# A change to a kernel

A Trainium2 kernel in raw Bass. Each change is traced through the code before it is run; then its result is given, and at the end why.

## The inputs

The reference program's inputs, by name, type and shape:

~~~text
x: float32 [2, 2048, 512]
ctx_2048: float32 [2, 77, 1024]
mask_BxS2_ik0: int32 [2, 77]
L0_attn_Wq: float32 [512, 512]
L0_attn_Wkv_short: float32 [512, 1024]
L0_attn_Wkv_long: float32 [512, 1024]
L0_attn_Wo: float32 [512, 512]
L0_attn_mix_weight: float32 []
L0_attn_decay_factor: float32 []
L0_xattn_b: float32 [1]
L0_ffn_w_gate: float32 [1408, 512]
L0_ffn_w_up: float32 [1408, 512]
L0_ffn_w_down: float32 [512, 1408]
~~~

## The kernel

This version passes the check below. Parts that the changes do not touch are left out, as marked.

~~~python
from contextlib import ExitStack
import concourse.bass as bass
from concourse import mybir
F32 = mybir.dt.float32
F16 = mybir.dt.float16
I32 = mybir.dt.int32
U32 = mybir.dt.uint32
ALU = mybir.AluOpType
ACT = mybir.ActivationFunctionType
AX = mybir.AxisListType
P = 128
B, L, H = 2, 2048, 512
# ... lines 13 to 16 left out
class Rises:
    def __init__(self, sem, per_pass, step=1, credit=0):
        self.sem, self.per_pass, self.step, self.credit = sem, per_pass, step, credit
    def at(self, n, k):
        return n * (self.per_pass * self.step) + (self.credit * self.per_pass + k) * self.step
    def before(self, n, k):
        return self.at(n, k) - self.per_pass * self.step
def wait_apart(eng, rises, value, passed):
    eng.wait_ge(rises.sem, value)
    eng.sem_inc(passed, 1)
def give_credit(pool, counts):
    for s in counts:
        if s.credit:
            pool.sem_inc(s.sem, s.credit * s.per_pass * s.step)
FF = 1408
FT = FF // P
# ... lines 33 to 36 left out
class Quantiser:
# ... lines 38 to 42 left out
    def __call__(self, n, src, dst, width, done):
        nc, dve, sig = self.nc, self.dve, self.links
        blocks = width // FP4
        amax, scale, inv, m = self.scratch
        by16 = lambda ap: ap.rearrange("p (b e) -> p b e", e=FP4)
        wide = lambda ap: ap[:, 0:blocks].unsqueeze(2).to_broadcast([P, blocks, FP4])
# ... lines 49 to 53 left out
        link(nc.vector.tensor_reduce(amax[:, 0:blocks], by16(src), AX.X, ALU.max, apply_absolute_value=True))
        link(nc.vector.tensor_scalar(scale[:, 0:blocks], amax[:, 0:blocks], 1.0 / 6.0, 1e-12, ALU.mult, ALU.max))
        link(nc.vector.reciprocal(inv[:, 0:blocks], scale[:, 0:blocks]))
# ... lines 57 to 59 left out
        link(nc.vector.tensor_tensor(t, t, m, ALU.add))
        link(nc.vector.tensor_tensor(t, t, m, ALU.subtract))
        last = nc.vector.tensor_tensor(by16(dst), by16(t), wide(scale), ALU.mult)
        last.then_inc(done.sem, 1)
def prepare(nc, mix_weight, decay_factor, gates, kinkA, kinkB, pos_scr, first_loads):
    with ExitStack() as ctx:
        sb = lambda name, shape, dt: ctx.enter_context(nc.sbuf_tensor(name, shape, dt))
        sem = lambda name: ctx.enter_context(nc.semaphore(name))
        dist_i = sb("dist_int", [P, 2, P], I32)
        dist = sb("dist", [P, 2, P], F32)
        pos_i = sb("pos_int", [1, L], I32)
        pos = sb("pos", [1, 2, L], F32)
        pos16 = sb("pos_parts", [1, 8, L], F16)
        gate_in, gate_exp, counted = sem("c_gate_in"), sem("c_gate_exp"), sem("c_counted")
        linked, parts_done, stored = sem("c_linked"), sem("c_parts_done"), sem("c_stored")
        block = ctx.enter_context(nc.Block())
        @block.sync
        def _(sp):
# ... lines 78 to 82 left out
            sp.dma_start(pos_scr.rearrange("(o r) n -> o r n", o=1), pos16[:, :, :]).then_inc(stored, 16)
            sp.wait_ge(stored, 16)
        @block.gpsimd
        def _(pool):
            nc.gpsimd.iota(dist_i[:, 0, :], pattern=[[1, P]], base=0, channel_multiplier=-1).then_inc(counted, 1)
            nc.gpsimd.iota(dist_i[:, 1, :], pattern=[[-1, P]], base=0, channel_multiplier=1).then_inc(counted, 1)
            nc.gpsimd.iota(pos_i[:, :], pattern=[[1, L]], base=0, channel_multiplier=0).then_inc(counted, 1)
# ... lines 90 to 94 left out
        def _(dve):
# ... lines 96 to 103 left out
            link(nc.vector.tensor_scalar(gates[:, 4:5], gates[:, 3:4], -1.0, 1.0, ALU.mult, ALU.add))
            link(nc.vector.tensor_scalar(gates[:, 5:6], gates[:, 1:2], -1.0, 1.0, ALU.mult, ALU.add))
            link(nc.vector.tensor_scalar(gates[:, 6:7], gates[:, 5:6], -2.0, None, ALU.mult))
            dve.wait_ge(counted, 3)
# ... lines 108 to 122 left out
NG = L // GROUP
TG = GROUP // P
QKT = 3 * H // P
# ... lines 126 to 128 left out
DOWN_TILES = (6, FT - 6)
# ... lines 130 to 137 left out
def project(nc, x, w, weights, xg, x_in, qk_scr, v_scr, w_gate, w_up, w_down, wgu, wd_scr):
    with ExitStack() as ctx:
        sb = lambda name, shape, dt: ctx.enter_context(nc.sbuf_tensor(name, shape, dt))
        ps = lambda name, shape, dt: ctx.enter_context(nc.psum_tensor(name, shape, dt))
        sem = lambda name: ctx.enter_context(nc.semaphore(name))
# ... lines 143 to 162 left out
        passed = sem("p_passed")
# ... lines 164 to 170 left out
        copied = Rises(sem("p_copied"), KT, credit=1)
        copied_lo = Rises(sem("p_copied_lo"), KT, credit=1)
# ... lines 173 to 175 left out
        product = Rises(sem("p_product"), QKT + VT, credit=1)
        hi_done = Rises(sem("p_hi"), QKT)
        lo_done = Rises(sem("p_lo"), QKT)
        vs_done = Rises(sem("p_vs"), TG, credit=1)
        vl_done = Rises(sem("p_vl"), TG, credit=1)
        stored = [Rises(sem(f"p_stored{i}"), QKT // 4, 16, credit=1) for i in range(4)]
        v_stored = [Rises(sem(f"p_v_stored{i}"), 1, 16, credit=1) for i in range(2)]
# ... lines 183 to 185 left out
        w_turned = Rises(sem("w_turned"), JOBS, credit=1)
        w_copied = Rises(sem("w_copied"), JOBS)
        down_stored = Rises(sem("w_down_stored"), 1, 16, credit=1)
# ... lines 189 to 194 left out
        def jobs(n, u, left):
            first = u * DOWN_TILES[0]
            tiles = [(0, n, w_gate, 0, H), (1, n, w_up, 0, H), (2, n // 2, w_down, first, DOWN_TILES[u] * P)]
# ... lines 198 to 206 left out
        def bank_free(eng, n, j):
# ... lines 208 to 212 left out
            elif k < QKT:
# ... lines 214 to 219 left out
        def _(sp):
            def load_job(n, u, left, k):
                _, row, src, first, width = jobs(n, u, left)[k]
                if k >= 3 or not isinstance(n, int) or n > 0:
                    sp.wait_ge(quantised.sem, quantised.at(n, count_before(n) + k - 2))
                sp.dma_start(raw[:, k % 3, 0:width], src[bass.ds(row * P, P), first * P:first * P + width])\
                    .then_inc(raw_in[k % 3].sem, 16)
            def after_product(n, u, left, m):
                for k in range(len(jobs(n, u, left))):
                    if m == JOB_AT[k] + 2:
                        if k + 3 < len(jobs(n, u, left)):
                            load_job(n, u, left, k + 3)
                        elif left:
                            load_job(n + 1, 1 - u, 2, k % 3)
                    if k == 2 and m == JOB_AT[k] + JOB_TURN + 2:
                        sp.wait_ge(w_copied.sem, w_copied.at(n, count_before(n) + 3))
                        first, count = u * DOWN_TILES[0], DOWN_TILES[u]
                        sp.dma_start(wd_scr[:, first:first + count, bass.ds(n // 2 * P, P)], down_T[:, 0:count, :])\
# ... lines 238 to 240 left out
            def group(n, u, left):
# ... lines 242 to 244 left out
                for m in range(QKT):
                    sp.wait_ge(lo_done.sem, lo_done.at(n, m + 1))
                    sp.dma_start(qk_scr[m // KT, bass.ds(n // NG, 1), (m % KT) * P:(m % KT + 1) * P, :,
                                        bass.ds(n % NG, 1), :].rearrange("o p two u n -> (o p) (two u) n"),
                                 parts[:, m % 4, :, :]).then_inc(stored[m % 4].sem, 16)
# ... lines 250 to 256 left out
            for s in stored + v_stored:
# ... lines 258 to 260 left out
        def _(pool):
            give_credit(pool, [copied, copied_lo, product, vs_done, vl_done, w_turned, down_stored] + stored + v_stored)
# ... lines 263 to 275 left out
        def _(dve):
            def measure(n, u):
# ... lines 278 to 280 left out
                for t in range(TG):
                    wait_apart(dve, stat, stat.at(n, t + 1), passed)
# ... lines 283 to 329 left out
        def _(act):
# ... lines 331 to 337 left out
            def group(n, u, left):
                for m in range(QKT):
# ... lines 340 to 342 left out
                    s = stored[m % 4]
# ... lines 344 to 346 left out
                    for k, (kind, row, _, _, width) in enumerate(jobs(n, u, left)):
                        if m == JOB_AT[k] + JOB_TURN:
                            number = count_before(n) + k
                            wait_apart(act, w_turned, w_turned.at(n, number + 1), passed)
                            if kind == 2:
                                wait_apart(act, down_stored, down_stored.before(n, 1), passed)
                                dst = down_T[:, 0:width // P, :]
                            else:
                                dst = wgu[:, 0:KT, kind, bass.ds(row * P, P)]
                            nc.scalar.copy(dst, wt[:, 0:width].rearrange("p (c q) -> p c q", q=P)).then_inc(w_copied.sem, 1)
                if left:
                    copy_turned(n + 1, 1 - u)
                for t in range(TG):
                    j = QKT + 2 * t
                    act.wait_ge(product.sem, product.at(n, j + 1))
                    if t == 0:
                        act.wait_ge(v_stored[0].sem, v_stored[0].before(n, 1))
                    nc.scalar.activation(v_heads[:, 0, :, t, :], mm[:, j % 4, :].rearrange("p (h d) -> p h d", d=HD), ACT.Copy,
                                         scale=1.0 / UPSCALE).then_inc(vs_done.sem, 1)
            def split_weights(i):
                act.wait_ge(weights[i], 16)
                nc.scalar.activation(w_parts[:, 0, :, i * H:(i + 1) * H], w[:, :, i * H:(i + 1) * H], ACT.Copy, scale=UPSCALE)\
                    .then_inc(w_hi, 1)
            act.wait_ge(consts, 2)
            root(0)
            split_weights(0)
            copy_turned(0, 0)
            for i in range(1, 5):
                split_weights(i)
            over_groups(act, group)
        @block.tensor
        def _(pe):
            pe.wait_ge(consts, 2)
            def turn(n, u):
                pe.wait_ge(normed.sem, normed.at(n, TG))
                for c in range(KT):
                    pe.wait_ge(copied_lo.sem, copied_lo.at(n, c - 1) if c >= 2 else copied_lo.before(n, KT - 1 + c))
                    for t in range(TG):
                        last = nc.tensor.transpose(tp[:, c % 2, t * P:(t + 1) * P], xg[:, u, t, c * P:(c + 1) * P], ident[:, :])
                    last.then_inc(turned.sem, 1)
            def group(n, u, left):
                pe.wait_ge(copied_lo.sem, copied_lo.at(n, KT))
                for m in range(QKT):
                    pe.wait_ge(w_lo, m // KT + 1)
                    bank_free(pe, n, m)
                    for c in range(KT):
                        for a, b in PRODUCTS:
                            last = nc.tensor.matmul(mm[:, m % 4, :], w_parts[:, a, c, m * P:(m + 1) * P], xT[:, u, c, b, :],
                                                    start=c == 0 and a == b, stop=c == KT - 1 and a == 1)
                    last.then_inc(product.sem, 1)
                    for k, (_, _, _, _, width) in enumerate(jobs(n, u, left)):
                        if m == JOB_AT[k] + JOB_TURN:
                            number = count_before(n) + k
                            pe.wait_ge(quantised.sem, quantised.at(n, number + 1))
                            if number or not isinstance(n, int) or n > 0:
                                pe.wait_ge(w_copied.sem, w_copied.at(n, number))
                            for j in range(width // P):
                                last = nc.tensor.transpose(wt[:, j * P:(j + 1) * P], quant[:, k % 3, j * P:(j + 1) * P],
                                                           ident[:, :])
                            last.then_inc(w_turned.sem, 1)
                if left:
                    turn(n + 1, 1 - u)
                for t in range(TG):
                    for a in range(2):
                        j = QKT + 2 * t + a
                        pe.wait_ge(w_lo, 4 + a)
                        bank_free(pe, n, j)
                        for c in range(KT):
                            for i, k in PRODUCTS:
                                last = nc.tensor.matmul(mm[:, j % 4, :], xT[:, u, c, k, t * P:(t + 1) * P],
                                                        w_parts[:, i, c, (3 + a) * H:(4 + a) * H],
                                                        start=c == 0 and i == k, stop=c == KT - 1 and i == 1)
                        last.then_inc(product.sem, 1)
            turn(0, 0)
            over_groups(pe, group)
KB = L // P
NQ = L // BANK
CHUNKS = KB * NQ
UNITS = 4
PASSES = B * NH // 2
PBUF = 8
TURN = 7
PARTS3 = 3 * HD
NPOS = 6
# ... lines 431 to 446 stand in the diff
    k = (i - ASTEPS) % KB * NQ
    return (1 if i < ASTEPS else 2), list(range(k, k + NQ))
EARLY = (KB - ASTEPS) * NQ
ROW_LOADS = UNITS + 6 * UNITS // 2
def attend(nc, qk_scr, v_scr, gates, kinkA, kinkB, pos_scr, attn_scr):
    with ExitStack() as ctx:
        sb = lambda name, shape, dt: ctx.enter_context(nc.sbuf_tensor(name, shape, dt))
        ps = lambda name, shape, dt: ctx.enter_context(nc.psum_tensor(name, shape, dt))
        sem = lambda name: ctx.enter_context(nc.semaphore(name))
        q_op = [sb(f"q_operand{w}", [P, L], F16) for w in range(UNITS)]
        q_up = [sb(f"q_operand_above{w}", [P, L], F16) if w % 2 == 0 else None for w in range(UNITS)]
        k_op = [sb(f"k_operand{w}", [P, L], F16) for w in range(UNITS)]
        v_op = sb("v_operand", [P, UNITS, KB, HD], F32)
# ... lines 460 to 466 stand in the diff
        oT = sb("o_T", [P, 2, BANK], F32)
        sums = sb("sums_T", [P, BANK], F32)
        inv = sb("sums_inverse", [P, BANK], F32)
        o_w = sb("o_weighed", [P, 2, BANK], F32)
        o_mix = sb("o_mixed", [P, 2, BANK], F32)
        ident = sb("ident_f32", [P, P], F32)
        ident16 = sb("ident_f16", [P, P], F16)
        pa = ps("scores_qk", [P, 3, BANK], F32)
        pb = ps("scores_kq", [P, 2, BANK], F32)
        po = ps("outputs_T", [P, BANK], F32)
        pc = ps("sums", [P, BANK], F32)
        pt = ps("turned", [P, BANK], F32)
        consts = sem("a_consts")
        chain = sem("a_const_chain")
        rows = sem("a_rows")
        passed = sem("a_passed")
        opened = [Rises(sem(f"a_opened{w}"), 10 - 3 * (w % 2), 16) for w in range(UNITS)]
        maxrow = [Rises(sem(f"a_maxrow{w}"), 2 - w % 2, 16) for w in range(UNITS)]
        scoredA = Rises(sem("a_scored_qk"), UNITS * CHUNKS)
        maxed = Rises(sem("a_maxed"), UNITS * (CHUNKS + 1), credit=1)
        turned = Rises(sem("a_max_turned"), UNITS)
        roundm = Rises(sem("a_max_rounded"), UNITS)
        scoredB = Rises(sem("a_scored_kq"), UNITS * CHUNKS)
# ... lines 490 to 498 stand in the diff
        weighed = Rises(sem("a_weighed"), UNITS, credit=1)
        mixed = Rises(sem("a_mixed"), 2)
        stored = [Rises(sem(f"a_stored{p}"), NQ, 16, credit=1) for p in range(2)]
        block = ctx.enter_context(nc.Block())
        def after(w, n, last, steps=1):
            return (w + steps, n) if w + steps < UNITS else None if last else (w + steps - UNITS, n + 1)
        def unit_before(w, n, first):
            return (w - 1, n) if w > 0 else None if first else (UNITS - 1, n - 1)
        @block.sync
        def _(sp):
            def load(w, n):
                p, a = divmod(w, 2)
                head = n * 2 + p
                def scr(which, part):
                    return qk_scr[which, bass.ds(head // NH, 1), bass.ds(head % NH * HD, HD), part, :, :]\
                        .rearrange("o d u n -> (o d) (u n)")
                s = opened[w].sem
                for dst in (q_op[w], q_up[w]) if a == 0 else (q_op[w],):
                    for r, part in enumerate((0, 0, 1)):
                        sp.dma_start(dst[r * HD:(r + 1) * HD, :], scr(0, part)).then_inc(s, 16)
                for r, part in enumerate((0, 1, 0)):
                    sp.dma_start(k_op[w][r * HD:(r + 1) * HD, :], scr(1 + a, part)).then_inc(s, 16)
                if not isinstance(n, int) or n > 0:
                    sp.wait_ge(summed.sem, summed.before(n, (w + 1) * KB))
                sp.dma_start(v_op[:, w, :, :], v_scr[a, bass.ds(head, 1), :, :, :].rearrange("o p k d -> p (o k) d"))\
                    .then_inc(s, 16)
            def place_max(w, n):
                sp.wait_ge(roundm.sem, roundm.at(n, w + 1))
                for dst in (q_op[w], q_up[w]) if w % 2 == 0 else (q_op[w],):
                    sp.dma_start(dst[MROW:MROW + 1, :], maxT[:, w % 2, :]).then_inc(maxrow[w].sem, 16)
            def store(p, n):
                sp.wait_ge(mixed.sem, mixed.at(n, p + 1))
                for qt in range(NQ):
                    dst = attn_scr[bass.ds(n * 2 + p, 1), :, qt * BANK:(qt + 1) * BANK]
                    sp.dma_start(dst.rearrange("o d q -> (o d) q"), o_mix[qt * HD:(qt + 1) * HD, p, :])\
                        .then_inc(stored[p].sem, 16)
            load(0, 0)
            for w in (0, 2):
                one, minus_one = (pos_scr[r:r + 1, :].to_broadcast([3, L]) for r in (6, 7))
                for dst, src in ((k_op[w], (one, pos_scr[0:3, :], pos_scr[6:7, :])), (q_op[w], (pos_scr[3:6, :], one)),
                                 (q_up[w], (pos_scr[0:3, :], minus_one))):
                    for third, part in enumerate(src):
                        row = PARTS3 + 3 * third
                        sp.dma_start(dst[row:min(row + 3, MROW + third // 2), :], part).then_inc(rows, 16)
            sp.wait_ge(consts, 4)
            for w in (1, 3):
                sp.dma_start(k_op[w][MROW:MROW + 1, :], pos_scr[6:7, :]).then_inc(rows, 16)
            for w in range(1, UNITS):
                load(w, 0)
            sp.wait_ge(rows, 16 * ROW_LOADS)
            place_max(0, 0)
            def one_pass(n, first, last):
                for w in range(UNITS):
                    if after(w, n, last):
                        place_max(*after(w, n, last))
                    if w == 0 and not first:
                        store(1, n - 1)
                    if w == 2:
                        store(0, n)
                    if not last:
                        sp.wait_ge(scoredB.sem, scoredB.at(n, (w + 1) * CHUNKS))
                        load(w, n + 1)
            one_pass(0, True, False)
            with nc.Fori(0, (PASSES - 2) // TURN, engines=[sp.engine], hint_back_edge=True) as m:
                for i in range(TURN):
                    one_pass(m * TURN + (i + 1), False, False)
            one_pass(PASSES - 1, False, True)
            store(1, PASSES - 1)
            for s in stored:
# ... lines 568 to 574 stand in the diff
            nc.gpsimd.affine_select(out=ident[:, :], in_=ident[:, :], compare_op=ALU.not_equal, fill=1.0, base=0,
                                    pattern=[[-1, P]], channel_multiplier=1).then_inc(chain, 1)
            pool.wait_ge(chain, 2)
            nc.gpsimd.tensor_copy(ident16[:, :], ident[:, :]).then_inc(consts, 1)
# ... lines 579 to 608 stand in the diff
        @block.scalar
        def _(act):
            def round_max(w, n):
                act.wait_ge(turned.sem, turned.at(n, w + 1))
                if w >= 2:
                    act.wait_ge(maxrow[w - 2].sem, maxrow[w - 2].at(n, maxrow[w - 2].per_pass))
                elif not isinstance(n, int) or n > 0:
                    s = maxrow[w + 2]
# ... lines 617 to 623 stand in the diff
            def one_pass(n, first, last):
                for w in range(UNITS):
                    back = unit_before(w, n, first)
                    for kb in range(KB):
                        if back and kb == TAKE_SUMS:
                            take_sums(*back)
                        if kb == (TURN_MAX + 2) % KB and after(w, n, last):
                            round_max(*after(w, n, last))
                        u, b = divmod(w * KB + kb - PBUF, KB)
                        act.wait_ge(summed.sem, summed.at(n, u * KB + b + 1))
# ... lines 634 to 641 stand in the diff
                            nc.scalar.activation(probs[:, kb % PBUF, qt * BANK:(qt + 1) * BANK], pb[:, k % 2, :], ACT.Exp)\
                                .then_inc(expd.sem, 1)
            one_pass(0, True, False)
            with nc.Fori(0, (PASSES - 2) // TURN, engines=[act.engine], hint_back_edge=True) as m:
                for i in range(TURN):
                    one_pass(m * TURN + (i + 1), False, False)
            one_pass(PASSES - 1, False, True)
            take_sums(UNITS - 1, PASSES - 1)
        @block.vector
        def _(dve):
            for w in (1, 3):
                nc.vector.memset(q_op[w][PARTS3:P, :], 0.0)
                nc.vector.memset(k_op[w][PARTS3:P, :], 0.0).then_inc(consts, 1)
            def max_chunk(w, n, c):
                k = w * CHUNKS + c
                dve.wait_ge(scoredA.sem, scoredA.at(n, k + 1))
                nc.vector.reduce_max(rowmax[:, w % 2, c // NQ, c % NQ:c % NQ + 1], pa[:, k % 3, :], AX.X)\
                    .then_inc(maxed.sem, 1)
            def negate(w, n):
                dve.wait_ge(maxed.sem, maxed.at(n, (w + 1) * (CHUNKS + 1) - 1))
                nc.vector.tensor_reduce(negmax[:, w % 2, :], rowmax[:, w % 2, :, :], AX.X, ALU.max, negate=True)\
                    .then_inc(maxed.sem, 1)
            for c in range(CHUNKS):
                max_chunk(0, 0, c)
            negate(0, 0)
            for c in range(EARLY):
                max_chunk(1, 0, c)
            def take(w, n):
                dve.wait_ge(summed.sem, summed.at(n, (w + 1) * KB))
                nc.vector.tensor_copy(oT[:, w % 2, :], po[:, :]).then_inc(taken.sem, 1)
            def invert(w, n, r):
                dve.wait_ge(sums_out.sem, sums_out.at(n, w + 1))
                nc.vector.reciprocal(inv[:, r * P:(r + 1) * P], sums[:, r * P:(r + 1) * P]).then_inc(inverted.sem, 1)
            def weigh(w, n):
                dve.wait_ge(taken.sem, taken.at(n, w + 1))
                dve.wait_ge(inverted.sem, inverted.at(n, (w + 1) * NQ))
                nc.vector.scalar_tensor_tensor(o_w[:, w % 2, :], oT[:, w % 2, :], gates[:, 3 + w % 2:4 + w % 2], inv[:, :],
                                               ALU.mult, ALU.mult).then_inc(weighed.sem, 1)
            def mix(p, n):
                dve.wait_ge(weighed.sem, weighed.at(n, 2 * p + 2))
                dve.wait_ge(stored[p].sem, stored[p].before(n, NQ))
                nc.vector.tensor_tensor(o_mix[:, p, :], o_w[:, 0, :], o_w[:, 1, :], ALU.add).then_inc(mixed.sem, 1)
            def one_pass(n, first, last):
                for w in range(UNITS):
                    ahead, back = after(w, n, last), unit_before(w, n, first)
                    for i in range(KB):
                        if i == KB - 1:
                            take(w, n)
                        if back and INVERT <= i < INVERT + NQ:
                            invert(*back, i - INVERT)
                        if back and i == WEIGH:
                            weigh(*back)
                        distance, chunks = chunks_of(i)
                        unit = after(w, n, last, distance)
                        for c in chunks if unit else ():
                            max_chunk(*unit, c)
                            if c == CHUNKS - 1:
                                negate(*unit)
                        if back and i == MIX and back[0] % 2:
                            mix(back[0] // 2, back[1])
            one_pass(0, True, False)
            with nc.Fori(0, (PASSES - 2) // TURN, engines=[dve.engine], hint_back_edge=True) as m:
                for i in range(TURN):
                    one_pass(m * TURN + (i + 1), False, False)
            one_pass(PASSES - 1, False, True)
            end = (UNITS - 1, PASSES - 1)
            for r in range(NQ):
                invert(*end, r)
            weigh(*end)
            mix(1, PASSES - 1)
        @block.tensor
        def _(pe):
            pe.wait_ge(consts, 4)
            pe.wait_ge(rows, 16 * ROW_LOADS)
            def score(out, lhsT, rhs, start, stop):
                return nc.tensor.matmul(out, lhsT, rhs, start=start, stop=stop, skip_group_check=True)
            def runs(tile, chunk):
                r = tile - chunk * NQ
                if r < 0:
                    return [(0, NQ, 1)]
                if r >= NQ:
                    return [(0, NQ, -1)]
                return [x for x in ((0, r, -1), (r, 1, 0), (r + 1, NQ - 1 - r, 1)) if x[1]]
            def scores_for_max(w, n, c):
                t, kc = divmod(c, NQ)
                k = w * CHUNKS + c
                if c == 0:
                    pe.wait_ge(opened[w].sem, opened[w].at(n, opened[w].per_pass))
                if k >= 3:
                    pe.wait_ge(maxed.sem, maxed.at(n, k - 2 + (k - 3) // CHUNKS))
                else:
                    m = max(j for j in range(UNITS * CHUNKS) if j % 3 == k)
                    pe.wait_ge(maxed.sem, maxed.before(n, m + 1 + m // CHUNKS))
                bank = pa[:, k % 3, :]
                if w % 2:
                    last = score(bank, q_op[w][0:PARTS3, t * P:(t + 1) * P],
                                 k_op[w][0:PARTS3, kc * BANK:(kc + 1) * BANK], True, True)
                else:
                    for i, (r, m, side) in enumerate(runs(t, kc)):
                        q = (q_up if side > 0 else q_op)[w]
                        out = bank[:, r * P:(r + m) * P]
                        last = score(out, q[0:MROW, t * P:(t + 1) * P],
                                     k_op[w][0:MROW, kc * BANK + r * P:kc * BANK + (r + m) * P], i == 0, side != 0)
                        if side == 0:
                            last = score(out, ident16[:, :], kinkA[:, :], False, True)
                last.then_inc(scoredA.sem, 1)
            def turn_max(w, n):
                pe.wait_ge(maxed.sem, maxed.at(n, (w + 1) * (CHUNKS + 1)))
                if w > 0 or not isinstance(n, int) or n > 0:
                    pe.wait_ge(roundm.sem, roundm.at(n, w))
                nc.tensor.transpose(pt[0:KB, 0:P], negmax[:, w % 2, :], ident[:, :]).then_inc(turned.sem, 1)
            def scores_for_exp(w, n, kb, qt):
                if kb == 0 and qt == 0:
                    pe.wait_ge(maxrow[w].sem, maxrow[w].at(n, maxrow[w].per_pass))
                number = (w * KB + kb) * NQ + qt
                pe.wait_ge(expd.sem, expd.at(n, number - 1))
                k = k_op[w][0:MROW + 1, kb * P:(kb + 1) * P]
                bank = pb[:, number % 2, :]
                if w % 2:
                    last = score(bank, k, q_op[w][0:MROW + 1, qt * BANK:(qt + 1) * BANK], True, True)
                else:
                    for j, (r, m, side) in enumerate(runs(kb, qt)):
                        q = (q_up if side < 0 else q_op)[w]
                        out = bank[:, r * P:(r + m) * P]
                        last = score(out, k, q[0:MROW + 1, qt * BANK + r * P:qt * BANK + (r + m) * P], j == 0, side != 0)
                        if side == 0:
                            for part in range(2):
                                last = score(out, ident16[:, :], kinkB[:, part, :], False, part == 1)
                last.then_inc(scoredB.sem, 1)
            def times_v(w, n, kb):
                if kb == 0:
                    pe.wait_ge(taken.sem, taken.at(n, w))
                pe.wait_ge(expd.sem, expd.at(n, (w * KB + kb + 1) * NQ))
                for qt in range(NQ):
                    last = nc.tensor.matmul(po[qt * HD:(qt + 1) * HD, :], v_op[:, w, kb, :],
                                            probs[:, kb % PBUF, qt * BANK:(qt + 1) * BANK], start=kb == 0, stop=kb == KB - 1)
                last.then_inc(summed.sem, 1)
            def count(src, done, first, last):
                for qt in range(NQ):
# ... lines 781 to 800 stand in the diff
            for c in range(EARLY):
                scores_for_max(1, 0, c)
                if NQ <= c < NQ + 6:
                    scores_for_exp(0, 0, *divmod(c - NQ, NQ))
            def one_pass(n, first, last):
                for w in range(UNITS):
                    ahead, back = after(w, n, last), unit_before(w, n, first)
                    def scores(kb, qt):
                        if kb < KB:
                            scores_for_exp(w, n, kb, qt)
                        elif ahead:
                            scores_for_exp(*ahead, kb - KB, qt)
                    for i in range(KB):
                        distance, chunks = chunks_of(i)
                        unit = after(w, n, last, distance)
                        def maxima(c):
                            if unit:
                                scores_for_max(*unit, chunks[c])
                        times_v(w, n, i)
                        counts(w, n, i)
                        if back:
                            counts(*back, KB + i)
                        scores(i + 1, 2)
                        maxima(0)
                        scores(i + 1, 3)
                        maxima(1)
                        if ahead and i == TURN_MAX:
                            turn_max(*ahead)
                        maxima(2)
                        scores(i + 2, 0)
                        maxima(3)
                        scores(i + 2, 1)
            one_pass(0, True, False)
            with nc.Fori(0, (PASSES - 2) // TURN, engines=[pe.engine], hint_back_edge=True) as m:
                for i in range(TURN):
                    one_pass(m * TURN + (i + 1), False, False)
            one_pass(PASSES - 1, False, True)
            end = (UNITS - 1, PASSES - 1)
            for i in range(KB):
                counts(*end, KB + i)
CTX, CD = 77, 1024
XH, XD = 8, 64
PAIR = 2 * CTX
FC = 4
FW = FF // FC
NT = B * L // P
MASKED = -1e30
def finish(nc, x, attn_scr, wo, ctx_in, mask, bias, wgu, wd_scr, out):
    with ExitStack() as ctx:
        sb = lambda name, shape, dt: ctx.enter_context(nc.sbuf_tensor(name, shape, dt))
        ps = lambda name, shape, dt: ctx.enter_context(nc.psum_tensor(name, shape, dt))
        sem = lambda name: ctx.enter_context(nc.semaphore(name))
        wo_sb = sb("wo_sb", [P, KT, H], F32)
        wd = sb("w_down", [P, FT, H], F32)
        ident = sb("identity", [P, P], F32)
        ctx_sb = sb("ctx_sb", [CTX, B, CD], F32)
        kx = sb("kx", [P, B, XH // 2, PAIR], F32)
        mask_i = sb("mask_int", [P, B, CTX], I32)
        mask_f = sb("mask_f", [P, B, CTX], F32)
        bias_f = sb("bias_f", [P, 1], F32)
        mask_x = sb("mask_x", [P, B, XH, CTX], F32)
        eps = sb("eps_f", [P, 1], F32)
        xt = sb("x_tile", [P, 2, H], F32)
        aT = sb("attn_T", [P, 2, KT, P], F32)
        x1 = sb("x1", [P, H], F32)
        x2 = sb("x2", [P, 2, H], F32)
        ln = sb("ln_out", [P, H], F32)
        warmed = sb("warmed", [P, 5], F32)
        stats = sb("stats_f", [P, 6], F32)
        mv = sb("mean_var_f", [P, 2], F32)
        std = sb("std_f", [P, 1], F32)
        rstd = sb("rstd_f", [P, 1], F32)
        qT = sb("q_T", [P, KT, P], F32)
        lg = sb("logits", [P, XH, CTX], F32)
        lmax = sb("logit_max", [P, XH], F32)
        lsum = sb("prob_sum", [P, XH], F32)
        linv = sb("prob_sum_inverse", [P, XH], F32)
        pT = sb("probs_x_T", [CTX, XH, P], F32)
        xo = sb("x_out", [P, H], F32)
        xq = sb("x_quantised", [P, H], F32)
# ... lines 881 to 892 left out
        S = lambda name, per, step=1, credit=0: Rises(sem("f_" + name), per, step, credit)
        weights, wd_in, k_turned, k_copied, mask_link, ident0, ready, passed = (sem("f_" + k) for k in
            ("weights", "down_weights", "k_turned", "k_copied", "mask_link", "ident0", "constants", "passed"))
# ... lines 896 to 903 left out
        x_product, x_scaled, summed2 = S("x_product", 1), S("x_scaled", 1, credit=1), S("x2", 1)
        x_quant, xq_turned, xq_copied = S("x_quant", 1), S("xq_turned", 1), S("xq_copied", 1, credit=1)
        link_x, link_h = S("link_x", Quantiser.steps - 1), S("link_h", FC * (Quantiser.steps - 1))
        gated, silued, hidden = S("gate_up", FC, credit=1), S("silu", FC, credit=1), S("hidden", FC, credit=1)
        h_quant, h_turned, h_copied = S("h_quant", FC, credit=1), S("h_turned", 3, credit=1), S("h_copied", 3, credit=1)
        down, summed3 = S("down", 1, credit=1), S("y", 1, credit=1)
        block = ctx.enter_context(nc.Block())
        HB = [(0, 4), (4, 4), (8, 3)]
# ... lines 912 to 926 left out
        def _(sp):
# ... lines 928 to 932 left out
            def load(t, n):
                sp.dma_start(aT[:, t, :, :], attn_scr[bass.ds(n // KB, 1), :, bass.ds(n % KB * P, P)]
# ... lines 935 to 953 left out
        def _(pool):
            give_credit(pool, got + sent + [x_scaled, xq_copied, gated, silued, hidden, h_quant, h_turned, h_copied, down, summed3])
# ... lines 956 to 962 left out
        def _(act):
# ... lines 964 to 975 left out
            def slot(kind, n, t):
# ... lines 977 to 979 left out
                elif kind == "query":
                    act.wait_ge(q_turned.sem, q_turned.at(n, 1))
                    nc.scalar.copy(qT[:, :, :], pt[:, :].rearrange("p (c q) -> p c q", q=P)).then_inc(q_copied.sem, 1)
                elif kind == "logit":
# ... lines 984 to 986 left out
                elif kind == "prob":
# ... lines 988 to 991 left out
                elif kind == "cross":
# ... lines 993 to 995 left out
                elif kind == "xT":
                    act.wait_ge(xq_turned.sem, xq_turned.at(n, 1))
                    nc.scalar.copy(xqT[:, t, :, :], pt[:, :].rearrange("p (c q) -> p c q", q=P)).then_inc(xq_copied.sem, 1)
                elif kind in ("hT", "dn0", "dn1"):
                    i = ("hT", "dn0", "dn1").index(kind)
# ... lines 1001 to 1008 left out
                elif kind[:2] == "ff":
# ... lines 1010 to 1015 left out
        def _(dve):
# ... lines 1017 to 1021 left out
            link(nc.vector.tensor_scalar(mask_f[:, :, :], mask_f[:, :, :], -1.0, 1.0, ALU.mult, ALU.add), 2)
            link(nc.vector.tensor_scalar(mask_f[:, :, :], mask_f[:, :, :], MASKED, bias_f[:, 0:1], ALU.mult, ALU.add), 3)
# ... lines 1024 to 1027 left out
            def layer_norm(n, k, src, written, dst):
                dve.wait_ge(written.sem, written.at(n, 1))
                nc.vector.bn_stats(stats[:, :], src).then_inc(stat.sem, 1)
                wait_apart(dve, stat, stat.at(n, k), passed)
# ... lines 1032 to 1036 left out
            def slot(kind, n, t):
                if kind == "norm":
                    dve.wait_ge(o_product.sem, o_product.at(n, 1))
                    nc.vector.tensor_tensor(x1[:, :], pl[:, 0, :], xt[:, t, :], ALU.add).then_inc(summed1.sem, 1)
                    layer_norm(n, 1, x1[:, :], summed1, ln[:, :])
                elif kind == "logit":
                    dve.wait_ge(logits.sem, logits.at(n, 1))
                    half = XH // 2 * CTX
                    nc.vector.scalar_tensor_tensor(
                        lg[:, :, :].rearrange("p (g h) s -> p g (h s)", g=2), pl[:, :, 0:half], float(XD) ** -0.5,
                        mask_x[:, bass.ds(n // KB, 1), :, :].rearrange("p o (g h) s -> p (o g) (h s)", g=2),
                        ALU.mult, ALU.add).then_inc(scaled.sem, 1)
# ... lines 1049 to 1053 left out
                elif kind == "prob":
                    dve.wait_ge(exped.sem, exped.at(n, 1))
                    nc.vector.tensor_reduce(lsum[:, :], lg[:, :, :], AX.X, ALU.add).then_inc(psummed.sem, 1)
                    dve.wait_ge(psummed.sem, psummed.at(n, 1))
                    nc.vector.reciprocal(linv[:, :], lsum[:, :]).then_inc(pinv.sem, 1)
                elif kind == "cross":
# ... lines 1060 to 1066 left out
                    nc.vector.tensor_tensor(x2[:, t, :], xo[:, :], x1[:, :], ALU.add).then_inc(summed2.sem, 1)
# ... lines 1068 to 1071 left out
                elif kind == "dn3":
                    dve.wait_ge(down.sem, down.at(n, 1))
                    dve.wait_ge(sent[t].sem, sent[t].before(n // 2, 1))
                    nc.vector.tensor_tensor(yo[:, t, :], pg[:, 0, 0, :], x2[:, t, :], ALU.add).then_inc(summed3.sem, 1)
                elif kind[:2] == "ff":
# ... lines 1077 to 1087 left out
        def _(pe):
# ... lines 1089 to 1107 left out
            def slot(kind, n, t):
# ... lines 1109 to 1114 left out
                elif kind == "query":
# ... lines 1116 to 1118 left out
                elif kind == "logit":
                    pe.wait_ge(q_copied.sem, q_copied.at(n, 1))
                    for c in range(KT):
                        last = nc.tensor.matmul(pl[:, c // 2, (c % 2) * PAIR:(c % 2 + 1) * PAIR], qT[:, c, :],
                                                kx[:, bass.ds(n // KB, 1), c, :].rearrange("p o s -> p (o s)"),
                                                start=True, stop=True)
                    last.then_inc(logits.sem, 1)
                elif kind == "prob":
# ... lines 1127 to 1131 left out
                elif kind == "cross":
                    pe.wait_ge(p_copied.sem, p_copied.at(n, 2))
                    for h in range(XH):
                        last = nc.tensor.matmul(pl[:, 0, h * XD:(h + 1) * XD], pT[:, h, :],
                                                ctx_sb[:, bass.ds(n // KB, 1), H + h * XD:H + (h + 1) * XD]
                                                .rearrange("p o d -> p (o d)"), start=True, stop=True)
                    last.then_inc(x_product.sem, 1)
                elif kind == "xT":
                    pe.wait_ge(x_quant.sem, x_quant.at(n, 1))
                    turn(xq, xq_turned)
                elif kind == "hT":
                    turn_hidden(n, 0)
                elif kind[:2] == "dn":
                    i = int(kind[2])
                    first, count = (HB + [(FT - 1, 1)])[i]
                    if i == 2:
                        count -= 1
# ... lines 1149 to 1152 left out
                    for c in range(first, first + count):
                        if c == first + count - 1 and i < 2:
# ... lines 1155 to 1158 left out
                elif kind[:2] == "ff":
# ... lines 1160 to 1170 left out
def kernel(**inputs):
# ... lines 1172 to 1182 left out
    out = nc.dram_tensor("out", (B * L // P, P, H), F32, kind="ExternalOutput").ap()
    qk_scr = nc.dram_tensor("qk_parts_dram", (3, B, H, 2, NG, GROUP), F16, kind="Internal").ap()
    pos_scr = nc.dram_tensor("positions_dram", (8, L), F16, kind="Internal").ap()
    attn_scr = nc.dram_tensor("attention_dram", (B, H, L), F32, kind="Internal").ap()
    x = aps["x"]
    v_scr = nc.dram_tensor("v_dram", (2, B * NH, P, KB, HD), F32, kind="Internal").ap()
# ... lines 1189 to 1191 left out
    with (nc.sbuf_tensor("w_gate_up", [P, KT, 2, FF], F32) as wgu, nc.sbuf_tensor("gates", [P, 8], F32) as gates,
          nc.sbuf_tensor("kink_qk", [P, P], F16) as kinkA, nc.sbuf_tensor("kink_kq", [P, 2, P], F16) as kinkB):
        with ExitStack() as ctx:
            w = ctx.enter_context(nc.sbuf_tensor("w_qkv", [P, KT, 5 * H], F32))
            xg = ctx.enter_context(nc.sbuf_tensor("x_groups", [P, 2, TG, H], F32))
            weights = [ctx.enter_context(nc.semaphore(f"p_weights{i}")) for i in range(5)]
# ... lines 1198 to 1210 left out
    return r.results[0]["out"].reshape(B, L, H)
~~~

## The check

Each version is built for the chip and then run in the instruction-level simulator with its race detector on. The run must end, and the outputs must be finite and agree with the reference within bounds. A version can fail by a data race, a semaphore race, a deadlock, NaN or inf, wrong values, a read of memory that it has not written, or a refusal by the build. The simulator fills memory that was never written with NaN and refuses most reads of bytes that still belong to an earlier tile.

## Change 1, to the kernel above

~~~diff
--- before.py
+++ after.py
@@ -431,16 +431,16 @@
 MROW = PARTS3 + NPOS
 ASTEPS = 10
 TURN_MAX = 10
-INVERT = 5
+INVERT = 6
 WEIGH = 10
 MIX = 11
-BY_POOL = (0, 1, 3, 5, 7, 9, 11, 13, 14)
-BY_DMA = ((2, 6, 10), (4, 8, 12, 15))
+BY_DMA = (0, 3, 6, 9, 12, 15)
+BY_POOL = tuple(b for b in range(KB) if b not in BY_DMA)
 ADDS = len(BY_POOL) - 1
-POURS = [len(blocks) for blocks in BY_DMA]
-COUNT_POURED = (14, KB + 3)
+POURS = len(BY_DMA)
 COUNT_ADDED = KB + 1
-TAKE_SUMS = 5
+COUNT_POURED = KB + 4
+TAKE_SUMS = 6
 def adds_until(kb):
     return max(1, BY_POOL.index(kb))
 def chunks_of(i):
@@ -460,7 +460,7 @@
         ones = sb("ones", [P, HD], F32)
         probs = sb("probs_T", [P, PBUF, L], F32)
         added_sum = sb("probs_added", [P, 2, L], F32)
-        poured_sum = [sb(f"probs_poured{i}", [P, L], F32) for i in range(2)]
+        poured_sum = sb("probs_poured", [P, 2, L], F32)
         rowmax = sb("rowmax_parts", [P, 2, KB, NQ], F32)
         negmax = sb("negmax", [P, 2, KB], F32)
         maxT = sb("negmax_T", [KB, 2, P], F16)
@@ -490,9 +490,9 @@
         expd = Rises(sem("a_exp"), UNITS * CHUNKS, credit=1)
         summed = Rises(sem("a_pv"), UNITS * KB, credit=1)
         added = Rises(sem("a_added"), UNITS * ADDS, credit=1)
-        poured = [Rises(sem(f"a_poured{i}"), UNITS * POURS[i], 16) for i in range(2)]
+        poured = Rises(sem("a_poured"), UNITS * POURS, 16)
         counted = Rises(sem("a_counted"), UNITS, credit=1)
-        counted_poured = [Rises(sem(f"a_counted_poured{i}"), UNITS, credit=1) for i in range(2)]
+        counted_poured = Rises(sem("a_counted_poured"), UNITS, credit=1)
         taken = Rises(sem("a_o_taken"), UNITS, credit=1)
         sums_out = Rises(sem("a_sums_out"), UNITS, credit=1)
         inverted = Rises(sem("a_inverted"), UNITS * NQ)
@@ -568,7 +568,7 @@
                 sp.wait_ge(s.sem, s.at(PASSES - 1, s.per_pass))
         @block.gpsimd
         def _(pool):
-            give_credit(pool, [maxed, expd, summed, added, counted, taken, sums_out, weighed] + counted_poured + stored)
+            give_credit(pool, [maxed, expd, summed, added, counted, taken, sums_out, weighed, counted_poured] + stored)
             nc.gpsimd.memset(ones[:, :], 1.0).then_inc(consts, 1)
             nc.gpsimd.memset(ident[:, :], 0.0).then_inc(chain, 1)
             pool.wait_ge(chain, 1)
@@ -579,30 +579,30 @@
             def add(w, n, b):
                 total = added_sum[:, w % 2, :]
                 wait_apart(pool, expd, expd.at(n, (w * KB + b + 1) * NQ), passed)
-                if b == 1:
-                    first = probs[:, 0, :]
+                if b == BY_POOL[1]:
+                    first = probs[:, BY_POOL[0], :]
                     wait_apart(pool, counted, counted.at(n, w - 1), passed)
                 else:
                     first = total
                     wait_apart(pool, added, added.at(n, w * ADDS + adds_until(b) - 1), passed)
                 nc.gpsimd.tensor_tensor(total, first, probs[:, b % PBUF, :], ALU.add).then_inc(added.sem, 1)
-            def pour(w, n, b, c):
-                i = BY_DMA[c].index(b)
+            def pour(w, n, b):
+                i = BY_DMA.index(b)
+                total = poured_sum[:, w % 2, :]
                 wait_apart(pool, expd, expd.at(n, (w * KB + b + 1) * NQ), passed)
                 if i == 0:
-                    wait_apart(pool, counted_poured[c], counted_poured[c].at(n, w), passed)
-                    nc.gpsimd.dma_start(poured_sum[c][:, :], probs[:, b % PBUF, :]).then_inc(poured[c].sem, 16)
+                    wait_apart(pool, counted_poured, counted_poured.at(n, w - 1), passed)
+                    nc.gpsimd.dma_start(total, probs[:, b % PBUF, :]).then_inc(poured.sem, 16)
                 else:
-                    wait_apart(pool, poured[c], poured[c].at(n, w * POURS[c] + i), passed)
-                    nc.gpsimd.dma_start(poured_sum[c][:, :], probs[:, b % PBUF, :], accum_op=ALU.add)\
-                        .then_inc(poured[c].sem, 16)
+                    wait_apart(pool, poured, poured.at(n, w * POURS + i), passed)
+                    nc.gpsimd.dma_start(total, probs[:, b % PBUF, :], accum_op=ALU.add).then_inc(poured.sem, 16)
             def one_pass(n):
                 for w in range(UNITS):
-                    for b in range(1, KB):
-                        if b in BY_POOL:
+                    for b in range(KB):
+                        if b in BY_DMA:
+                            pour(w, n, b)
+                        elif b != BY_POOL[0]:
                             add(w, n, b)
-                        else:
-                            pour(w, n, b, int(b in BY_DMA[1]))
             with nc.Fori(0, PASSES // 2, engines=[pool.engine], hint_back_edge=True) as m:
                 for i in range(2):
                     one_pass(m * 2 + i)
@@ -617,7 +617,7 @@
                     act.wait_ge(s.sem, s.before(n, s.per_pass))
                 nc.scalar.copy(maxT[:, w % 2, :], pt[0:KB, 0:P]).then_inc(roundm.sem, 1)
             def take_sums(w, n):
-                act.wait_ge(counted_poured[1].sem, counted_poured[1].at(n, w + 1))
+                act.wait_ge(counted_poured.sem, counted_poured.at(n, w + 1))
                 act.wait_ge(weighed.sem, weighed.at(n, w))
                 nc.scalar.copy(sums[:, :], pc[:, :]).then_inc(sums_out.sem, 1)
             round_max(0, 0)
@@ -634,8 +634,7 @@
                         if b in BY_POOL:
                             act.wait_ge(added.sem, added.at(n, u * ADDS + adds_until(b)))
                         elif u >= 0 or not first:
-                            c = int(b in BY_DMA[1])
-                            act.wait_ge(poured[c].sem, poured[c].at(n, u * POURS[c] + BY_DMA[c].index(b) + 1))
+                            act.wait_ge(poured.sem, poured.at(n, u * POURS + BY_DMA.index(b) + 1))
                         for qt in range(NQ):
                             k = (w * KB + kb) * NQ + qt
                             act.wait_ge(scoredB.sem, scoredB.at(n, k + 1))
@@ -781,20 +780,18 @@
                     mm = nc.tensor.matmul(pc[qt * HD:(qt + 1) * HD, :], ones[:, :], src[:, qt * BANK:(qt + 1) * BANK],
                                           start=first, stop=last)
                 mm.then_inc(done.sem, 1)
-            def count_poured(w, n, c):
-                if c == 0:
-                    pe.wait_ge(sums_out.sem, sums_out.at(n, w))
-                pe.wait_ge(poured[c].sem, poured[c].at(n, (w + 1) * POURS[c]))
-                count(poured_sum[c], counted_poured[c], c == 0, c == 1)
             def count_added(w, n):
+                pe.wait_ge(sums_out.sem, sums_out.at(n, w))
                 pe.wait_ge(added.sem, added.at(n, (w + 1) * ADDS))
-                count(added_sum[:, w % 2, :], counted, False, False)
+                count(added_sum[:, w % 2, :], counted, True, False)
+            def count_poured(w, n):
+                pe.wait_ge(poured.sem, poured.at(n, (w + 1) * POURS))
+                count(poured_sum[:, w % 2, :], counted_poured, False, True)
             def counts(w, n, i):
-                for c in range(2):
-                    if i == COUNT_POURED[c]:
-                        count_poured(w, n, c)
                 if i == COUNT_ADDED:
                     count_added(w, n)
+                if i == COUNT_POURED:
+                    count_poured(w, n)
             for c in range(CHUNKS):
                 scores_for_max(0, 0, c)
             turn_max(0, 0)
~~~

### Trace

1. The hunks, in order.
 - Constants: `INVERT` 5→6, `TAKE_SUMS` 5→6. `BY_DMA` becomes one chain (0,3,6,9,12,15), so `POURS` is 6. `BY_POOL` is (1,2,4,5,7,8,10,11,13,14), so `ADDS` is 9. `COUNT_ADDED` is 17 and `COUNT_POURED` is 20.
 - SBUF: two `probs_poured{i}` tensors of [P, 2048] become one `[P, 2, L]`.
 - Semaphores: two `a_poured{i}` become one `a_poured` (24 increments of 16 a pass, no credit). Two `a_counted_poured{i}` become one with credit.
 - `give_credit`: the list follows the new names.
 - Pool: `add` starts at block 2 from slot 1. `pour` alternates `poured_sum[:, w % 2, :]`, and its first wait moves from `at(n, w)` to `at(n, w - 1)`.
 - ACT: `take_sums` and the slot waits use the single semaphores.
 - PE: `count_added` now opens the `pc` group and `count_poured` closes it.

2. Space and names. Both forms of the poured sums take 16 KiB per partition, so SBUF does not grow. Every printed use of `poured`, `counted_poured` and `poured_sum` has lost its index `[c]`. The accumulating DMA still comes from the Pool queue; the Trainium skill ties accumulation in DMA to that software path, so it is legal.

3. Does the Pool sum start from written bytes? `add` runs first at b = 2, since `elif b != BY_POOL[0]` skips b = 1. It waits `expd` for block 2; ACT writes blocks in order and raises `expd` per chunk, so slot 1 is covered too. For b = 4, `adds_until` is 2 and the wait is for one add; for b = 14 it is 9, waiting for eight. Nine adds match `ADDS`. The buffer is `added_sum[:, w % 2]`, guarded by `counted.at(n, w - 1)`, which means unit w-2 has been counted. At n = 0, w = 0 the value is 3 against a credit of 4. That chain is consistent.

4. PE group in `pc`. `count_added` at i = 1 of the next unit waits `sums_out.at(n, w)` (the previous unit's sums have been copied out), then starts with `start=True`. `count_poured` at i = 4 stops the group. The wait on `sums_out` moved with the opening matmul, as needed. `take_sums` waits `counted_poured.at(n, w + 1)`, the closing increment, so it reads a finished bank.

5. ACT and DVE placement. ACT takes the sums at kb = 6 and PE counts at i = 4, where PE needs only exponentials through block 4. No cycle appears. DVE inverts at i = 6, 7, 8, 9 and weighs at 10. `take_sums` also waits `weighed.at(n, w)`, which holds back an overwrite of `sums`. The tail, `counts(*end, KB + i)` for i to 15, reaches 17 and 20.

6. Slot release in `probs`. For a Pool block ACT waits `added` at `adds_until(b)`; for b = 1 that is the add of blocks 1 and 2, which reads slot 1. For a DMA block it waits `u * 6 + index + 1` pours. During pass 0, unit 0, the DMA wait is skipped for u = -1 and the `added` one is met by credit. The numbers are right if each count stands for the pours in order; that has to be tested next.

7. Are two pours ever in flight on `poured`? Inside a unit no: `wait_apart(pool, poured, poured.at(n, w * POURS + i), passed)` demands all earlier increments. The unit's first pour has no such wait. It waits `expd` for its block 0, and `counted_poured.at(n, w - 1)`.
 - Take n = 0. Unit 0 issues pour b = 15 (call it A), which lifts `poured` from 80 to 96 as it lands. Pool's next instruction group is unit 1, b = 0 (call it B), which would lift it by another 16.
 - B waits `counted_poured.at(0, 0)` = 4, already given as credit, and `expd` for unit 1, block 0.
 - In the middle, w = 2: the wait means unit 0 has been counted; A is then unit 1's last pour. Still nothing about A.

8. Could the `expd` wait order B after A by another route? ACT writes unit 1, block 0 into slot 0, whose earlier holder is b = 8, a Pool block: it waits `added`, not `poured`. Slot 7, holding block 15, is awaited only at kb = 7 of unit 1. PE's scores for block 0 of unit 1 are issued during unit 0 and do not wait on `poured`; `count_poured(0, 0)` comes at i = 4. So no path leads from A's completion to B's issue.
 The old code had `counted_poured[c].at(n, w)`: the previous unit on that chain counted, which needed all its pours. That wait also ordered the semaphore. The double buffering keeps the data of `poured_sum` apart but removes this order.

9. Does queue order close it? Both DMAs come from the Pool queue. The Trainium skill says the 16 engines finish independently, that each posts its own +1, and that two DMAs in flight sharing a semaphore let a wait pass before the earlier has fully landed. So no.

10. Who waits on the ambiguous value? PE's `poured.at(0, 6)` = 96 in `count_poured`, and ACT's wait of 96 for b = 15 at kb = 7. From 80, A and B may contribute 32 in any mixture; for example, 10 from A and 6 from B reach 96. Then PE may read `poured_sum[:, 0, :]` while A is still accumulating, and ACT may overwrite slot 7 while A still reads it. Pool's own wait for pour b = 3 of unit 1 asks for 112, both complete, and is sound. ACT's wait for b = 12 asks for 80, and A is issued only after Pool has seen 80, so it is sound too.

11. Deadlock, once more: Pool's order 14, 15, 0 depends on exponentials that ACT can make, since slot 0 needs only `added` for block 8, issued earlier. No cycle forms.

12. Weighing. Arithmetic, coverage of the 16 blocks, PSUM groups and space hold. The fault is at each unit boundary: pours A and B on one semaphore, unordered, with waits for 96 (and each later multiple of 96) that either can fill. The data hazards on `poured_sum` and slot 7 follow from that ambiguous wait, so the expected first failure is a semaphore race, met at the boundary of units 0 and 1.

Verdict before the run: it fails with a semaphore race (chance of passing: 7 in 100).

### Result

The version failed with a semaphore race.

~~~text
SemaphoreRace: PE (I-27589) waits for semaphore $166 a_poured >= 96, which can be met by Pool (I-5199) (incremented it to 96) and also by Pool (I-5199) (incremented it to 96), Pool (I-5208) (incremented it to 112), Pool (I-5224) (incremented it to 128): on hardware the wait may pass after either.
~~~

## Trying a fix

Steps 7 to 10 found it: PE's wait for `a_poured` >= 96 is `count_poured(0, 0)`; I-5199 raising to 96 is pour A, I-5208 to 112 pour B. The first-pour branch must supply A's completion before B is issued; that keeps one chain and both buffers.

~~~diff
--- before.py
+++ after.py
@@ -593,4 +593,5 @@
                 if i == 0:
                     wait_apart(pool, counted_poured, counted_poured.at(n, w - 1), passed)
+                    wait_apart(pool, poured, poured.at(n, w * POURS), passed)
                     nc.gpsimd.dma_start(total, probs[:, b % PBUF, :]).then_inc(poured.sem, 16)
                 else:
~~~

Every pour now follows the full count of the one before, across units and passes, so the waits of PE and ACT on `poured` each have one meaning. At n = 0, w = 0 the new value is 0 and passes at once. Pool pauses before block 0 only for a DMA already issued, so no cycle forms. `passed` rises once more a unit. The remaining risk is a later fault that the first one hid. Chance of passing: 88 in 100.

The patched version passed the check.

The run confirms that ordering each unit's first pour after the last one ends the race in the simulator; it was not run on a chip. The patch cures the fault with more order than the two halves of `poured_sum` need: pours A and B can no longer overlap. "Pool pauses before block 0 only for a DMA already issued" fits just the added wait; `expd` and `counted_poured` are waited for too. No other printed place needs mending.

## Why change 1 failed

The deciding rule is on the Trainium skill's DMA page: two DMAs in flight on one semaphore let a wait pass early, since each engine posts its own +1. The page reports stale reads on trn2, so a chip can be harmed: PE may read an unfinished sum, and ACT may overwrite slot 7. Before the change, `counted_poured[c].at(n, w)` put the chain's earlier pours first.

The trace in hindsight. The forecast before the first run was right. Steps 7, 8 and 10 decided it. Steps 7 and 8 hold, and so does step 10 but for "in any mixture", which is too wide: the increments are strongly ordered writes, so on each engine A's +1 lands before B's, and B never contributes more than A. The example of 10 from A and 6 from B is possible. Step 11's "only" leaves out that ACT also waits `summed` for block 8 before it refills slot 0, which makes no cycle. Recounted: `POURS` 6, `ADDS` 9, 96 = 6 * 16, and 112 = 7 * 16 for the value that unit 1's second pour waits for and its first pour reaches. The stale read of `poured_sum` and the overwrite of slot 7 are consequences that the message does not show; not run on a chip. The patched version, with all else unchanged, supports steps 3 to 6 and 11 in the simulator.

To carry over. When two DMAs raise one semaphore, a wait for the first one's count alone is sound only if the second is issued after that wait or after the first has landed in full; queue order is not enough. Where a double buffer relaxes a first-use wait by one unit, check that something still gives this order, or that each buffer has its own semaphore and a guard on its reuse.
